# A change to a kernel

A Trainium2 kernel in raw Bass. Each change is traced through the code before it is run; then its result is given, and at the end why.

## The inputs

From the reference program:

~~~python
kernel_name = 'mk_sandwich_d1_jaxref_r8_332a55'
_drawn_inputs = setup_inputs
def setup_inputs(seed: int=0):
    np.random.seed(seed)
    _w = jnp.asarray
    def _L0_attn_setup():
        import jax, jax.numpy as jnp
        import numpy as np
        B, L, H, N2 = (8, 256, 128, 32)
        def s4_kernel(log_dt, C_re, C_im, log_A_re, A_im, L):
            dt = jnp.exp(log_dt)
            C = C_re + 1j * C_im
            A = -jnp.exp(log_A_re) + 1j * A_im
            dtA = A * dt[:, None]
            Ck = C * (jnp.exp(dtA) - 1.0) / A
            K = jnp.exp(dtA[:, :, None] * jnp.arange(L, dtype=jnp.float32))
            return 2.0 * jnp.einsum('hn,hnl->hl', Ck, K).real
        key = jax.random.key(seed)
        ks = jax.random.split(key, 8)
        return {'x': jax.random.normal(ks[0], (B, L, H), dtype=jnp.float32), 'log_dt': jax.random.uniform(ks[1], (H,), dtype=jnp.float32) * (np.log(0.1) - np.log(0.001)) + np.log(0.001), 'C_re': jax.random.normal(ks[2], (H, N2), dtype=jnp.float32), 'C_im': jax.random.normal(ks[3], (H, N2), dtype=jnp.float32), 'log_A_re': jax.random.normal(ks[4], (H, N2), dtype=jnp.float32), 'A_im': jnp.ones((H, N2), dtype=jnp.float32), 'D': jax.random.normal(ks[5], (H,), dtype=jnp.float32), 'W': jax.random.normal(ks[6], (2 * H, H), dtype=jnp.float32) * (1.0 / np.sqrt(H)), 'b': jax.random.normal(ks[7], (2 * H,), dtype=jnp.float32) * 0.01}
    _L0_attn_in = _L0_attn_setup()
    def _L0_ffn_setup():
        import jax, jax.numpy as jnp
        import numpy as np
        DIM = 128
        HIDDEN = 384
        SCALE = 1.0 / 127.0
        def _dequant(w_int, dtype):
            return w_int.astype(dtype) * jnp.asarray(SCALE, dtype)
        key = jax.random.key(seed)
        k_x, k_g, k_u, k_d = jax.random.split(key, 4)
        x = jax.random.normal(k_x, (4, 256, DIM), dtype=jnp.float32)
        w_gate = jax.random.randint(k_g, (HIDDEN, DIM), -127, 128, dtype=jnp.int32)
        w_up = jax.random.randint(k_u, (HIDDEN, DIM), -127, 128, dtype=jnp.int32)
        w_down = jax.random.randint(k_d, (DIM, HIDDEN), -127, 128, dtype=jnp.int32)
        return {'x': x, 'w_gate': w_gate, 'w_up': w_up, 'w_down': w_down}
    _L0_ffn_in = _L0_ffn_setup()
    _d = {'L0_attn_x': _L0_attn_in['x'], 'L0_attn_log_dt': _L0_attn_in['log_dt'], 'L0_attn_C_re': _L0_attn_in['C_re'], 'L0_attn_C_im': _L0_attn_in['C_im'], 'L0_attn_log_A_re': _L0_attn_in['log_A_re'], 'L0_attn_A_im': _L0_attn_in['A_im'], 'L0_attn_D': _L0_attn_in['D'], 'L0_attn_W': _L0_attn_in['W'], 'L0_attn_b': _L0_attn_in['b'], 'L0_ffn_w_gate': _L0_ffn_in['w_gate'], 'L0_ffn_w_up': _L0_ffn_in['w_up'], 'L0_ffn_w_down': _L0_ffn_in['w_down']}
    _x0 = _d['L0_attn_x']
    _d['L0_attn_x'] = jax.random.normal(jax.random.fold_in(jax.random.key(seed), 1), (8, 512, 128), dtype=_x0.dtype)
    del _x0
    return _d
def setup_inputs(seed=0):
    import zlib
    import numpy as np
    out = dict(_drawn_inputs(seed))
    spreads = {'L0_attn_A_im': (1.0, 0.2)}
    factors = {'L0_attn_b': 8.0}
    for name, (base, spread) in spreads.items():
        noise = np.random.default_rng([zlib.crc32(name.encode()), seed]).standard_normal(out[name].shape)
        drawn = base * np.exp(spread * noise) if base else spread * noise
        out[name] = jnp.asarray(drawn.astype(out[name].dtype))
    for name, factor in factors.items():
        out[name] = (out[name] * factor).astype(out[name].dtype)
    return out
~~~

## The kernel

This version passes the check below. Parts that the changes do not touch are left out, as marked.

~~~python
from contextlib import ExitStack
import numpy as np
import concourse.bass as bass
from concourse import mybir
B, L, H, N2 = 8, 512, 128, 32
HID = 384
P = 128
M = L // 2
MT = M // P
F = L
FT = F // P
T = L // P
J = HID // P
HQ = H // 2
NR = 32
NA = L // NR
NA1 = NA + 1
PAIR = 2
EPS = 1e-5
SCALE = 1.0 / 127.0
ROUND = 1.5 * 2.0**23
TWO_PI = 6.283185
UNIT = T * H
# ... lines 24 to 27 left out
ALU = mybir.AluOpType
ACT = mybir.ActivationFunctionType
def shape_constants():
# ... lines 31 to 41 left out
    gen = np.concatenate([np.tile(powers, (P, 1)), np.where(is_re, 0.25, 0.0), *signs, np.full((P, 1), np.pi / 2)], axis=1)
    out = {"fwd": fwd, "inv": inv, "rot": rot, "gen": gen, "ident": np.eye(P), "parts3": np.eye(3)}
    return {k: np.ascontiguousarray(v, dtype=np.float32) for k, v in out.items()}
def build(nc, d):
    es = ExitStack()
    with es:
        def sb(name, shape, dt=F32):
            return es.enter_context(nc.sbuf_tensor(name, shape, dt))
        def sem(name):
            return es.enter_context(nc.semaphore(name))
# ... lines 52 to 60 left out
        ident = sb("ident", [P, P])
# ... lines 62 to 82 left out
        nb3 = sb("nb3", [P, 2, T])
        vh = sb("vh", [P, 2, L], F32R)
        vl = sb("vl", [P, 2, L], F32R)
        wh = sb("wh", [P, 2 * HID], F32R)
        wl = sb("wl", [P, 2 * HID], F32R)
        GA, GB = HQ * NA1, HQ * NR
        pool_a = sb("pool_a", [P, 2 * GA + 2 * GA + GA])
# ... lines 90 to 110 left out
        kfold_t = pool_c[:, 4 * L:5 * L].rearrange("p (c t h) -> p c t h", c=2, t=MT)
        vbuf = pool_c[:, 0:2 * UNIT].rearrange("p (s t h) -> p s t h", s=2, t=T)
        sg = pool_c[:, 2 * UNIT:4 * UNIT].rearrange("p (s l) -> p s l", s=2)
        hb = pool_c[:, 4 * UNIT:10 * UNIT].rearrange("p (s j l) -> p s j l", s=2, j=J)
        bank = [es.enter_context(nc.psum_tensor(f"bank{i}", [P, 512], F32)) for i in range(8)]
        ssm_in, gen_in, fwd_in, inv_in, misc_in, ffn_in, setup_p, bias_step = (sem(n) for n in "ssm_in gen_in fwd_in inv_in misc_in ffn_in setup_p bias_step".split())
# ... lines 117 to 122 left out
        re_done, terms_p, im_done, eo_done, odd_out, y_done, gelu_done, z_done = (sem(n) for n in "re_done terms_p im_done eo_done odd_out y_done gelu_done z_done".split())
        tanh_done, t_done, tu_done, bn2, mv2_s, step2, rs2, w2_done = (sem(n) for n in "tanh_done t_done tu_done bn2 mv2_s step2 rs2 w2_done".split())
        x1_done, bn3, mv3_s, step3, rs3_s, v_done, vt_done, vh_done = (sem(n) for n in "x1_done bn3 mv3_s step3 rs3_s v_done vt_done vh_done".split())
        vl_done, gu_done, silu_done, h_done, dn_done, bn4, mv4, step4 = (sem(n) for n in "vl_done gu_done silu_done h_done dn_done bn4 mv4 step4".split())
        rs4, w4_done, o_done, stored = (sem(n) for n in "rs4 w4_done o_done stored".split())
        x_in = [sem(f"x_in{j}") for j in range(B // PAIR)]
        pow_a, pow_b = gen[:, 0:NA1], gen[:, NA1:NA1 + NR]
        PH = NA1 + NR
        def rows(ap, n):
            return ap.unsqueeze(1).to_broadcast([P, n, ap.shape[1]])
        def cols(ap, n):
            return ap.unsqueeze(2).to_broadcast([P, ap.shape[1], n])
        def seq(ap, b):
            return ap[:, bass.ds(b, 1), :, :].rearrange("p a t h -> p (a t) h")
        def tile_of(ap, b, t):
            return ap[:, bass.ds(b, 1), t, :].rearrange("p a h -> p (a h)")
        def spectrum(c, b):
            return spec[:, c, :, bass.ds(b, 1), :].rearrange("p f a h -> p (f a) h")
        def fold_pair(tt, j, done):
            b = slice(PAIR * j, PAIR * j + PAIR)
            for mt in range(MT):
                for c, op in ((0, ALU.add), (1, ALU.subtract)):
                    last = tt(fold[:, c, mt, b, :], u_tok[:, b, MT + mt, :], u_tok[:, b, mt, :], op)
            last.then_inc(done, 1)
        def fwd_bank(j, ft):
            return ft if j < 3 else (5, 6, 4, 7)[ft]
        def past(i, n):
            return not isinstance(i, int) or i >= n
        def unit_steps(eng, lo, hi, step):
            with eng.Fori(lo // 2, hi // 2) as k:
                step(2 * k, 0)
                step(2 * k + 1, 1)
        block = es.enter_context(nc.Block())
        @block.sync
        def _(sp):
            sp.dma_start(ssm[:], d["ssm"].rearrange("p (k h) -> p k h", k=5)).then_inc(ssm_in, 16)
            xd = d["x"].rearrange("b (t p) h -> p b t h", p=P)
            def load_x(j):
                for b in range(PAIR * j, PAIR * j + PAIR):
                    sp.dma_start(x_tok[:, b], xd[:, b]).then_inc(x_in[j], 16)
            load_x(0)
            sp.dma_start(gen[:], d["gen"]).then_inc(gen_in, 16)
            sp.dma_start(fwd[:], d["fwd"].rearrange("p (c t f) -> p c t f", c=2, t=MT)).then_inc(fwd_in, 16)
            load_x(1)
            sp.dma_start(bias3[:], d["b"]).then_inc(misc_in, 16)
            sp.dma_start(parts3[:], d["parts3"]).then_inc(misc_in, 16)
            sp.dma_start(ident[:], d["ident"]).then_inc(misc_in, 16)
            sp.dma_start(rot[:], d["rot"].rearrange("p (c t) -> p c t", c=3)).then_inc(misc_in, 16)
            sp.dma_start(d_col[:], d["d"]).then_inc(misc_in, 16)
            sp.dma_start(w_out[:], d["w"]).then_inc(misc_in, 16)
            load_x(2)
            sp.dma_start(w_int[:], d["ffn"]).then_inc(ffn_in, 16)
            load_x(3)
            sp.dma_start(inv[:], d["inv"].rearrange("p (c t m) -> p c t m", c=2, t=FT)).then_inc(inv_in, 16)
            od = d["out"].rearrange("b (t p) h -> p b t h", p=P)
            with sp.Fori(0, B) as i:
                sp.wait_ge(o_done, i + 1)
                sp.dma_start(od[:, bass.ds(i, 1)], x_tok[:, bass.ds(i, 1)]).then_inc(stored, 16)
            sp.wait_ge(stored, 16 * B)
        @block.gpsimd
        def _(pool):
# ... lines 184 to 189 left out
            pool.wait_ge(setup_p, 4)
            def rstd(n, mean_var, rs_, nb_, step, done):
                k = rs_.shape[1]
                tt(rs_, mean_var[:, :, 1], eps_t[:, 0:k], ALU.add).then_inc(step, 1)
                pool.wait_ge(step, 3 * n + 1)
                tt(rs_, rs_, half_neg[:, 0:k], ALU.pow).then_inc(step, 1)
                pool.wait_ge(step, 3 * n + 2)
                tt(nb_, mean_var[:, :, 0], rs_, ALU.mult).then_inc(step, 1)
                pool.wait_ge(step, 3 * n + 3)
                tt(nb_, zero_t[:, 0:k], nb_, ALU.subtract).then_inc(done, 1)
            def ln1_rstd(j):
                pool.wait_ge(ln1_mv, j + 1)
                if j >= 2:
                    pool.wait_ge(u_ready, j - 1)
                rstd(j, mv[:, j % 2], rs[:, j % 2], nb[:, j % 2], ln1_step, ln1_rs)
            def ln1_fold(j):
                pool.wait_ge(u_ready, j + 1)
                fold_pair(nc.gpsimd.tensor_tensor, j, fold_ready)
# ... lines 208 to 210 left out
            def s_op(out, a, b, op):
                count[0] += 1
                tt(out, a, b, op).then_inc(g_sm, 1)
            def s_wait():
                pool.wait_ge(g_sm, count[0])
# ... lines 216 to 225 left out
            s_wait()
            s_op(sm[12], sm[6], sm[7], ALU.add)
            s_op(sm[14], sm[9], sm[8], ALU.subtract)
            s_op(sm[15], sm[10], sm[11], ALU.add)
            s_wait()
            ln1_rstd(1)
            pool.wait_ge(g_recip, 1)
            s_op(sm[14], sm[14], sm[13], ALU.mult)
            s_op(sm[15], sm[15], sm[13], ALU.mult)
            pool.wait_ge(g_mag_a, 1)
            pool.wait_ge(g_sin_a, 2)
            er = mag_a[:, :, NA]
            sin_a = k_a.rearrange("p v (h k) -> p v h k", h=HQ)
            s_op(sm[4], er, sin_a[:, 1, :, NA], ALU.mult)
            s_op(sm[5], er, sin_a[:, 0, :, NA], ALU.mult)
            s_wait()
            nc.gpsimd.tensor_scalar(sm[4], sm[4], -1.0, None, ALU.add).then_inc(g_sm, 1)
            count[0] += 1
            s_wait()
            s_op(sm[6], sm[14], sm[4], ALU.mult)
            s_op(sm[7], sm[15], sm[5], ALU.mult)
            s_op(sm[8], sm[14], sm[5], ALU.mult)
            s_op(sm[9], sm[15], sm[4], ALU.mult)
            s_wait()
            tt(sm[16], sm[6], sm[7], ALU.add).then_inc(g_ck, 1)
            tt(sm[17], sm[8], sm[9], ALU.subtract).then_inc(g_ck, 1)
            ln1_rstd(2)
            ln1_fold(1)
            pool.wait_ge(g_mag_b, 1)
            pool.wait_ge(g_sin_b, 1)
            tt(b_mat, mag_b.rearrange("p (h r) -> p h r", h=HQ), k_b.rearrange("p (h r) -> p h r", h=HQ), ALU.mult).then_inc(g_b, 1)
            ln1_fold(2)
            ln1_rstd(3)
            pool.wait_ge(ffn_w, 1)
            pool.wait_ge(ffn_wh, 1)
            tt(wl[:], w_ffn[:, 0:2 * HID], wh[:].bitcast(F32), ALU.subtract).then_inc(ffn_wl, 1)
            ln1_fold(3)
            def product(i, s):
                pool.wait_ge(k_ready, 2)
                if past(i, 2):
                    pool.wait_ge(eo_done, i - 1)
                else:
                    pool.wait_ge(fwd_out, FT)
                if past(i, 1):
                    pool.wait_ge(im_done, i)
                tt(term_p[:, 0], spectrum(0, i), kspec[:, 1], ALU.mult).then_inc(terms_p, 1)
                tt(term_p[:, 1], spectrum(1, i), kspec[:, 0], ALU.mult).then_inc(terms_p, 1)
                pool.wait_ge(terms_p, 2 * i + 2)
                tt(yspec[:, s, 1], term_p[:, 0], term_p[:, 1], ALU.add).then_inc(im_done, 1)
            def rstd2(i, s):
                pool.wait_ge(mv2_s, i + 1)
                rstd(i, mv[:, s, 0:T], rs[:, s, 0:T], nb[:, s, 0:T], step2, rs2)
            def rstd3(i, s):
                pool.wait_ge(mv3_s, i + 1)
                rstd(i, mv3[:, s], rs3[:, s], nb3[:, s], step3, rs3_s)
            def rstd4(i, s):
                pool.wait_ge(mv4, i + 1)
                rstd(i, mv[:, s, 0:T], rs[:, s, 0:T], nb[:, s, 0:T], step4, rs4)
            product(0, 0)
            product(1, 1)
            pool.wait_ge(fwd_out, 2 * FT)
            product(2, 0)
            def step(i, s):
                rstd2(i - 2, s)
                product(i + 2, s)
            product(3, 1)
            pool.wait_ge(fwd_out, FT * (B // PAIR))
            pool.wait_ge(u_ready, B // PAIR)
            unit_steps(pool, 2, B - 2, step)
            rstd2(B - 4, 0)
            rstd2(B - 3, 1)
            rstd3(0, 0)
            rstd3(1, 1)
            rstd2(B - 2, 0)
            rstd2(B - 1, 1)
            def ffn_step(i, s):
                rstd3(i + 2, s)
                rstd4(i - 1, 1 - s)
            rstd3(2, 0)
            ffn_step(1, 1)
            unit_steps(pool, 2, B - 2, ffn_step)
            rstd4(B - 3, 1)
            rstd4(B - 2, 0)
            rstd4(B - 1, 1)
        @block.scalar
        def _(act):
            a = nc.scalar.activation
            act.wait_ge(ssm_in, 16)
# ... lines 314 to 317 left out
            def normalise(src, dst, rs_, nb_, done):
                n = rs_.shape[1]
                for t in range(n):
                    last = a(dst(t), src(t), ACT.Identity, scale=rs_[:, t:t + 1], bias=nb_[:, t:t + 1])
                last.then_inc(done, 1)
            def ln1_norm(j):
                act.wait_ge(ln1_rs, j + 1)
                normalise(lambda n: tile_of(x_tok, PAIR * j + n // T, n % T), lambda n: tile_of(u_tok, PAIR * j + n // T, n % T),
                          rs[:, j % 2], nb[:, j % 2], u_ready)
            def evacuate(j, lo=0, hi=FT):
                for ft in range(lo, hi):
                    act.wait_ge(fwd_done, FT * j + ft + 1)
                    a(spec[:, :, ft, PAIR * j:PAIR * j + PAIR, :], bank[fwd_bank(j, ft)][:].rearrange("p (c b h) -> p c b h", c=2, b=PAIR),
                      ACT.Copy).then_inc(fwd_out, 1)
            ln1_norm(0)
            act.wait_ge(gen_in, 16)
            act.wait_ge(g_tb, 1)
            a(t_b, t_b, ACT.Identity, bias=gen[:, PH:PH + 1]).then_inc(g_tb_phase, 1)
            act.wait_ge(g_arg_b, 1)
            a(mag_b, mag_b, ACT.Exp).then_inc(g_mag_b, 1)
            act.wait_ge(g_fa, 2)
            a(k_a[:, 0], k_a[:, 0], ACT.Sin, scale=TWO_PI).then_inc(g_sin_a, 1)
            a(k_a[:, 1], k_a[:, 1], ACT.Sin, scale=-TWO_PI, bias=gen[:, PH + 4:PH + 5]).then_inc(g_sin_a, 1)
            ln1_norm(1)
            act.wait_ge(g_fb, 1)
            a(k_b, k_b, ACT.Sin, scale=TWO_PI).then_inc(g_sin_b, 1)
            evacuate(0)
            ln1_norm(2)
            act.wait_ge(misc_in, 96)
            a(w_out[:, 0:H], w_out[:, 0:H], ACT.Copy, scale=0.5).then_inc(w_half, 1)
            act.wait_ge(ffn_in, 16)
            a(w_ffn[:], w_int[:], ACT.Copy, scale=SCALE).then_inc(ffn_w, 1)
            act.wait_ge(ffn_w, 1)
            a(wh[:], w_ffn[:, 0:2 * HID], ACT.Copy).then_inc(ffn_wh, 1)
            evacuate(1)
            for n in range(2):
                act.wait_ge(k2_done, n + 1)
                a(k2s[:, 16 * n:16 * n + 16, :], bank[4 + n][0:2 * NA, :].rearrange("p (h r) -> p h r", h=16),
                  ACT.Copy).then_inc(k2_out, 1)
            ln1_norm(3)
            evacuate(2, 0, 2)
            act.wait_ge(kt_done, 1)
            a(kfold_t.rearrange("p c t h -> p (c t h)"), bank[6][:], ACT.Copy).then_inc(kt_out, 1)
            evacuate(2, 2, 4)
            evacuate(3, 0, 2)
            def odd_copy(i, s):
                act.wait_ge(eo_done, i + 1)
                if past(i, 2):
                    act.wait_ge(y_done, i - 1)
                a(odd[:, s], bank[s][:, M:2 * M], ACT.Copy).then_inc(odd_out, 1)
            def gelu(i, s):
                act.wait_ge(y_done, i + 1)
                if past(i, 2):
                    act.wait_ge(z_done, i - 1)
                a(yact[:, s], ypre[:, s], ACT.Gelu).then_inc(gelu_done, 1)
            def tanh(i, s):
                act.wait_ge(z_done, i + 1)
                if past(i, 2):
                    act.wait_ge(t_done, i - 1)
                for k in range(2):
                    g = bank[2 + 2 * s + k][:].rearrange("p (t o) -> p t o", t=2)[:, :, H:2 * H]
                    last = a(th[:, s, 2 * k:2 * k + 2, :], g, ACT.Tanh, scale=0.5)
                last.then_inc(tanh_done, 1)
            def norm2(i, s):
                act.wait_ge(rs2, i + 1)
                normalise(lambda t: tbuf[:, s, t], lambda t: tbuf[:, s, t], rs[:, s, 0:T], nb[:, s, 0:T], w2_done)
            def norm3(i, s):
                act.wait_ge(rs3_s, i + 1)
                if past(i, 2):
                    act.wait_ge(vt_done, i - 1)
                normalise(lambda t: tile_of(x_tok, i, t), lambda t: vbuf[:, s, t], rs3[:, s], nb3[:, s], v_done)
            def norm4(i, s):
                act.wait_ge(rs4, i + 1)
                if past(i, 2):
                    act.wait_ge(o_done, i - 1)
                normalise(lambda t: bank[4 + s][:, H * t:H * t + H], lambda t: tbuf[:, s, t], rs[:, s, 0:T], nb[:, s, 0:T], w4_done)
            def v_high(i, s):
                act.wait_ge(vt_done, i + 1)
                if past(i, 2):
                    act.wait_ge(gu_done, J * i - J)
                a(vh[:, s], bank[6 + s][:], ACT.Copy).then_inc(vh_done, 1)
            def silu(i, s, j):
                n = J * i + j
                r = (J * s + j) % 2
                act.wait_ge(gu_done, n + 1)
                if past(n, 2):
                    act.wait_ge(h_done, n - 1)
                a(sg[:, r], bank[2 * r][:], ACT.Silu).then_inc(silu_done, 1)
            def step(i, s, older=True):
                odd_copy(i, s)
                gelu(i, s)
                tanh(i - 1, 1 - s)
                if older:
                    norm2(i - 2, s)
            odd_copy(0, 0)
            gelu(0, 0)
            evacuate(3, 2, 4)
            step(1, 1, older=False)
            unit_steps(act, 2, B - 2, step)
            step(B - 2, 0)
            norm3(0, 0)
            step(B - 1, 1)
            v_high(0, 0)
            norm2(B - 2, 0)
            silu(0, 0, 0)
            norm3(1, 1)
            tanh(B - 1, 1)
            norm2(B - 1, 1)
            def ffn_step(i, s, prev=True, more=2):
                if prev:
                    silu(i, s, 0)
                if more >= 1:
                    v_high(i + 1, 1 - s)
                silu(i, s, 1)
                if more >= 2:
                    norm3(i + 2, s)
                silu(i, s, 2)
                if prev:
                    norm4(i - 1, 1 - s)
            ffn_step(0, 0, prev=False)
            ffn_step(1, 1)
            unit_steps(act, 2, B - 2, ffn_step)
            ffn_step(B - 2, 0, more=1)
            ffn_step(B - 1, 1, more=0)
            norm4(B - 1, 1)
        @block.vector
        def _(dve):
            tt, ts, stt = nc.vector.tensor_tensor, nc.vector.tensor_scalar, nc.vector.scalar_tensor_tensor
            def moments(n, src, st_, mv_, bn, done):
                k = st_.shape[1]
                for t in range(k):
                    nc.vector.bn_stats(st_[:, t, :], src(t)).then_inc(bn, 1)
                dve.wait_ge(bn, n + k)
                nc.vector.memset(held[:], 0.0)
                for t in range(k):
                    last = nc.vector.bn_aggr(mv_[:, t, :], st_[:, t, :])
                last.then_inc(done, 1)
            def ln1_moments(j):
                dve.wait_ge(x_in[j], 16 * PAIR)
                if j >= 2:
                    dve.wait_ge(ln1_rs, j - 1)
                moments(PAIR * T * j, lambda n: tile_of(x_tok, PAIR * j + n // T, n % T), st[:, j % 2], mv[:, j % 2], ln1_bn, ln1_mv)
# ... lines 460 to 475 left out
            dve.wait_ge(g_ka, 1)
            tt(k_a[:, 0], t_a, k_a[:, 1], ALU.subtract).then_inc(g_fa, 1)
            dve.wait_ge(g_fa, 1)
            stt(k_a[:, 1], k_a[:, 0], -1.0, k_a[:, 0], ALU.mult, ALU.max).then_inc(g_fa, 1)
            dve.wait_ge(g_tb_phase, 1)
            ts(k_b, t_b, ROUND, -ROUND, ALU.add, ALU.add).then_inc(g_kb, 1)
            dve.wait_ge(g_kb, 1)
            tt(k_b, t_b, k_b, ALU.subtract).then_inc(g_fb, 1)
            ln1_moments(2)
            dve.wait_ge(g_mag_a, 1)
# ... lines 486 to 506 left out
            def b_op(ins):
                bcount[0] += 1
                ins.then_inc(bias_step, 1)
                dve.wait_ge(bias_step, bcount[0])
            dve.wait_ge(g_b, 1)
            b_op(ts(bias3[:, 0:H], bias3[:, 0:H], 0.5, None, ALU.mult))
            b_op(nc.vector.tensor_copy(bias_b[:, 0], bias3[:]))
            b_op(tt(bias_w[:, 0], bias3[:], bias_b[:, 0], ALU.subtract))
            b_op(nc.vector.tensor_copy(bias_b[:, 1], bias_w[:, 0]))
            for n in range(2, 4):
                dve.wait_ge(k2_done, n + 1)
                nc.vector.tensor_copy(k2s[:, 16 * n:16 * n + 16, :],
                                      bank[4 + n][0:2 * NA, :].rearrange("p (h r) -> p h r", h=16)).then_inc(k2_out, 1)
            b_op(tt(bias_w[:, 1], bias_w[:, 0], bias_b[:, 1], ALU.subtract))
            b_op(ts(bias_w[:, 2], bias3[:], parts3[:, 0:1], None, ALU.mult))
            b_op(stt(bias_w[:, 3], bias_w[:, 0], parts3[:, 1:2], bias_w[:, 2], ALU.mult, ALU.add))
# ... lines 523 to 531 left out
            for q in range(2):
                high = kqv[:, q, NA // 2:NA, :]
                low = kqv[:, q, 0:NA // 2, :][:, ::-1, ::-1]
                for c, op in ((0, ALU.add), (1, ALU.subtract)):
                    tt(kfold[:, c, q].rearrange("p (a r) -> p a r", r=NR), high, low, op).then_inc(k_folded, 1)
            dve.wait_ge(kf_done, 1)
# ... lines 538 to 540 left out
            for c, k in ((0, 2), (1, 0)):
# ... lines 542 to 545 left out
                last.then_inc(k_ready, 1)
            def product(i, s):
                if past(i, 2):
                    dve.wait_ge(eo_done, i - 1)
                else:
                    dve.wait_ge(fwd_out, FT)
                    dve.wait_ge(k_ready, 2)
                tt(term[:, s, 0], spectrum(0, i), kspec[:, 0], ALU.mult).then_inc(terms, 1)
                tt(term[:, s, 1], spectrum(1, i), kspec[:, 1], ALU.mult).then_inc(terms, 1)
                dve.wait_ge(terms, 2 * i + 2)
                tt(yspec[:, s, 0], term[:, s, 0], term[:, s, 1], ALU.subtract).then_inc(re_done, 1)
            def unfold(i, s):
                dve.wait_ge(odd_out, i + 1)
                if past(i, 2):
                    dve.wait_ge(gelu_done, i - 1)
                tt(ypre[:, s, M:L], bank[s][:, 0:M], odd[:, s], ALU.add)
                tt(ypre[:, s, 0:M], bank[s][:, 0:M], odd[:, s], ALU.subtract).then_inc(y_done, 1)
            def gated(i, s):
                dve.wait_ge(tanh_done, i + 1)
                if past(i, 2):
                    dve.wait_ge(x1_done, i - 1)
                for k in range(2):
                    a_ = bank[2 + 2 * s + k][:].rearrange("p (t o) -> p t o", t=2)[:, :, 0:H]
                    last = stt(tbuf[:, s, 2 * k:2 * k + 2, :], th[:, s, 2 * k:2 * k + 2, :], 1.0, a_, ALU.add, ALU.mult)
                last.then_inc(t_done, 1)
            def add_u(i, s):
                dve.wait_ge(t_done, i + 1)
                tt(tbuf[:, s], tbuf[:, s], seq(u_tok, i), ALU.add).then_inc(tu_done, 1)
            def moments2(i, s):
                dve.wait_ge(tu_done, i + 1)
                moments(T * i, lambda t: tbuf[:, s, t], st[:, s, 0:T], mv[:, s, 0:T], bn2, mv2_s)
            def add_x(i, s):
                dve.wait_ge(w2_done, i + 1)
                tt(seq(x_tok, i), seq(x_tok, i), tbuf[:, s], ALU.add).then_inc(x1_done, 1)
            def moments3(i, s):
                dve.wait_ge(x1_done, i + 1)
                moments(T * i, lambda t: tile_of(x_tok, i, t), st3[:, s], mv3[:, s], bn3, mv3_s)
            def v_low(i, s):
                dve.wait_ge(vh_done, i + 1)
                tt(vl[:, s], bank[6 + s][:], vh[:, s].bitcast(F32), ALU.subtract).then_inc(vl_done, 1)
            def hidden(i, s, j):
                n = J * i + j
                r = (J * s + j) % 2
                dve.wait_ge(silu_done, n + 1)
                if j == 0 and past(i, 2):
                    dve.wait_ge(dn_done, i - 1)
                tt(hb[:, s, j], sg[:, r], bank[2 * r + 1][:], ALU.mult).then_inc(h_done, 1)
            def moments4(i, s):
                dve.wait_ge(dn_done, i + 1)
                moments(T * i, lambda t: bank[4 + s][:, H * t:H * t + H], st[:, s, 0:T], mv[:, s, 0:T], bn4, mv4)
            def add_out(i, s):
                dve.wait_ge(w4_done, i + 1)
                tt(seq(x_tok, i), seq(x_tok, i), tbuf[:, s], ALU.add).then_inc(o_done, 1)
            def step(i, s, older=True, more=True):
                unfold(i, s)
                if more:
                    product(i + 2, s)
                gated(i - 1, 1 - s)
                add_u(i - 1, 1 - s)
                moments2(i - 1, 1 - s)
                if older:
                    add_x(i - 2, s)
            product(0, 0)
            product(1, 1)
            unfold(0, 0)
            dve.wait_ge(fwd_out, 2 * FT)
            product(2, 0)
            step(1, 1, older=False)
            dve.wait_ge(fwd_out, FT * (B // PAIR))
            unit_steps(dve, 2, B - 2, step)
            step(B - 2, 0, more=False)
            moments3(0, 0)
            moments3(1, 1)
            step(B - 1, 1, more=False)
            v_low(0, 0)
            hidden(0, 0, 0)
            add_x(B - 2, 0)
            gated(B - 1, 1)
            add_u(B - 1, 1)
            moments2(B - 1, 1)
            def ffn_step(i, s, prev=True, more=2):
                if prev:
                    hidden(i, s, 0)
                if more >= 2:
                    moments3(i + 2, s)
                if more >= 1:
                    v_low(i + 1, 1 - s)
                hidden(i, s, 1)
                if prev:
                    moments4(i - 1, 1 - s)
                else:
                    add_x(B - 1, 1)
                hidden(i, s, 2)
                if prev:
                    add_out(i - 1, 1 - s)
            ffn_step(0, 0, prev=False)
            ffn_step(1, 1)
            unit_steps(dve, 2, B - 2, ffn_step)
            ffn_step(B - 2, 0, more=1)
            ffn_step(B - 1, 1, more=0)
            moments4(B - 1, 1)
            add_out(B - 1, 1)
        @block.tensor
        def _(pe):
            mm = nc.tensor.matmul
            pe.wait_ge(fwd_in, 16)
            def forward(j, ft):
                if ft == 0:
                    pe.wait_ge(fold_ready if j else fold0_ready, max(j, 1))
                if j == 1 or j == 2:
                    pe.wait_ge(fwd_out, FT * (j - 1) + ft + 1)
                if j == 3:
                    pe.wait_ge(*((kq_out, 2), (kt_out, 1), (k_ready, 2), (k_ready, 2))[ft])
                for c in range(2):
                    for mt in range(MT):
                        last = mm(bank[fwd_bank(j, ft)][:, PAIR * H * c:PAIR * H * (c + 1)], fwd[:, c, mt, P * ft:P * ft + P],
                                  fold[:, c, mt, PAIR * j:PAIR * j + PAIR, :].rearrange("p b h -> p (b h)"),
                                  start=(mt == 0), stop=(mt == MT - 1))
# ... lines 664 to 670 left out
            for h in range(HQ):
                last = mm(bank[4 + h // 16][0:2 * NA, NR * (h % 16):NR * (h % 16) + NR], p_mat[:, h, :], b_mat[:, h, :],
                          start=True, stop=True)
                if h % 16 == 15:
                    last.then_inc(k2_done, 1)
            pe.wait_ge(misc_in, 96)
            pe.wait_ge(k2_out, 4)
            for r in range(NR):
                last = nc.tensor.transpose(bank[4 + r // 16][0:HQ, 2 * NA * (r % 16):2 * NA * (r % 16) + 2 * NA],
                                           k2s[:, :, r], ident[0:2 * NA, 0:2 * NA])
                if r % 16 == 15:
                    last.then_inc(kq_done, 1)
# ... lines 683 to 685 left out
            for c in range(2):
                for mt in range(MT):
                    for q in range(2):
                        n = (c * MT + mt) * 2 + q
                        last = nc.tensor.transpose(bank[6][:, HQ * n:HQ * n + HQ], kfold[:, c, q, P * mt:P * mt + P],
                                                   ident[0:HQ, 0:HQ])
            last.then_inc(kt_done, 1)
            forward(2, 2)
            pe.wait_ge(kt_out, 1)
            for c in range(2):
                for ft in range(FT):
                    for mt in range(MT):
                        last = mm(bank[4 + 3 * c][:, H * ft:H * ft + H], fwd[:, c, mt, P * ft:P * ft + P], kfold_t[:, c, mt, :],
                                  start=(mt == 0), stop=(mt == MT - 1))
                last.then_inc(kf_done, 1)
# ... lines 701 to 703 left out
            def inverse(i, s):
                pe.wait_ge(re_done, i + 1)
                if past(i, 2):
                    pe.wait_ge(y_done, i - 1)
                else:
                    pe.wait_ge(fwd_out, 2 * FT + i + 1)
                for c in range(2):
                    if c == 1:
                        pe.wait_ge(im_done, i + 1)
                    for ft in range(FT):
                        last = mm(bank[s][:, M * c:M * c + M], yspec[:, s, c, ft, :], inv[:, c, ft, :],
                                  start=(ft == 0), stop=(ft == FT - 1))
                last.then_inc(eo_done, 1)
            def linear(i, s):
                pe.wait_ge(gelu_done, i + 1)
                if past(i, 2):
                    pe.wait_ge(t_done, i - 1)
                for t in range(T):
                    o = bank[2 + 2 * s + t // 2][:, 2 * H * (t % 2):2 * H * (t % 2) + 2 * H]
                    mm(o, ones3[:], bias_b[:, 2], start=True, stop=False)
                    last = mm(o, yact[:, s, P * t:P * t + P], w_out[:], start=False, stop=True)
                last.then_inc(z_done, 1)
            def turn_v(i, s):
                pe.wait_ge(v_done, i + 1)
                if past(i, 2):
                    pe.wait_ge(vl_done, i - 1)
                for t in range(T):
                    last = nc.tensor.transpose(bank[6 + s][:, P * t:P * t + P], vbuf[:, s, t, :], ident[:])
                last.then_inc(vt_done, 1)
            def gate_up(i, s, j):
                n = J * i + j
                r = (J * s + j) % 2
                if j == 0:
                    pe.wait_ge(vl_done, i + 1)
                if past(n, 2):
                    pe.wait_ge(h_done, n - 1)
                for k in range(2):
                    o = slice(HID * k + P * j, HID * k + P * j + P)
                    mm(bank[2 * r + k][:], wh[:, o], vh[:, s, :], start=True, stop=False)
                    mm(bank[2 * r + k][:], wh[:, o], vl[:, s, :], start=False, stop=False)
                    last = mm(bank[2 * r + k][:], wl[:, o], vh[:, s, :], start=False, stop=True)
                last.then_inc(gu_done, 1)
            def down(i, s):
                pe.wait_ge(h_done, J * i + J)
                if past(i, 2):
                    pe.wait_ge(w4_done, i - 1)
                for t in range(T):
                    for j in range(J):
                        last = mm(bank[4 + s][:, H * t:H * t + H], hb[:, s, j, P * t:P * t + P],
                                  w_ffn[:, 2 * HID + H * j:2 * HID + H * j + H], start=(j == 0), stop=(j == J - 1))
                last.then_inc(dn_done, 1)
# ... lines 755 to 761 left out
            pe.wait_ge(setup_p, 4)
            def step(i, s):
                inverse(i + 1, 1 - s)
                linear(i, s)
            step(0, 0)
            pe.wait_ge(fwd_out, 4 * FT)
            step(1, 1)
            unit_steps(pe, 2, B - 2, step)
            pe.wait_ge(ffn_wl, 1)
            step(B - 2, 0)
            turn_v(0, 0)
            pe.wait_ge(y_done, B)
            gate_up(0, 0, 0)
            linear(B - 1, 1)
            def ffn_step(i, s, prev=True, more=True):
                if prev:
                    gate_up(i, s, 0)
                if more:
                    turn_v(i + 1, 1 - s)
                gate_up(i, s, 1)
                if prev:
                    down(i - 1, 1 - s)
                gate_up(i, s, 2)
            ffn_step(0, 0, prev=False)
            pe.wait_ge(t_done, B)
            ffn_step(1, 1)
            unit_steps(pe, 2, B - 2, ffn_step)
            ffn_step(B - 2, 0)
            ffn_step(B - 1, 1, more=False)
            down(B - 1, 1)
def kernel(L0_attn_x, L0_attn_log_dt, L0_attn_C_re, L0_attn_C_im, L0_attn_log_A_re, L0_attn_A_im, L0_attn_D,
           L0_attn_W, L0_attn_b, L0_ffn_w_gate, L0_ffn_w_up, L0_ffn_w_down):
    import concourse.bacc as bacc
    from concourse.bass_utils import run_bass_kernel_spmd
    def spread(p):
        q = np.asarray(p).reshape(2, HQ, N2).transpose(0, 2, 1)
        return np.stack([q, q], axis=1).reshape(P, HQ)
    x = np.asarray(L0_attn_x)
    log_dt = np.broadcast_to(np.asarray(L0_attn_log_dt)[:, None], (H, N2))
# ... lines 801 to 809 left out
    arrays.update(shape_constants())
    nc = bacc.Bacc("TRN2", target_bir_lowering=False, num_devices=1)
    arrays = {f"in_{k}": np.ascontiguousarray(v) for k, v in arrays.items()}
    d = {k[3:]: nc.dram_tensor(k, v.shape, mybir.dt.from_np(v.dtype), kind="ExternalInput").ap() for k, v in arrays.items()}
    d["out"] = nc.dram_tensor("out", (B, L, H), F32, kind="ExternalOutput").ap()
    build(nc, d)
    got = run_bass_kernel_spmd(nc, [arrays], core_ids=[0]).results[0]["out"]
    return np.concatenate([got[:, M - 1::-1], got[:, M:]], axis=1)
~~~

## The check

Each version is built for the chip and then run in the instruction-level simulator with its race detector on. The run must end, and the outputs must be finite and agree with the reference within bounds. A version can fail by a data race, a semaphore race, a deadlock, NaN or inf, wrong values, a read of memory that it has not written, or a refusal by the build. The simulator fills memory that was never written with NaN and refuses most reads of bytes that still belong to an earlier tile.

## Change 1, to the kernel above

~~~diff
--- before.py
+++ after.py
@@ -146,6 +146,9 @@
             last.then_inc(done, 1)
         def fwd_bank(j, ft):
             return ft if j < 3 else (5, 6, 4, 7)[ft]
+        GATE_UP = ((0, 6), (1, 7))
+        def turn_bank(i, s):
+            return bank[6 + s] if isinstance(i, int) and i < 2 else bank[2 + s]
         def past(i, n):
             return not isinstance(i, int) or i >= n
         def unit_steps(eng, lo, hi, step):
@@ -232,6 +235,7 @@
             pool.wait_ge(g_recip, 1)
             s_op(sm[14], sm[14], sm[13], ALU.mult)
             s_op(sm[15], sm[15], sm[13], ALU.mult)
+            ln1_fold(1)
             pool.wait_ge(g_mag_a, 1)
             pool.wait_ge(g_sin_a, 2)
             er = mag_a[:, :, NA]
@@ -250,7 +254,6 @@
             tt(sm[16], sm[6], sm[7], ALU.add).then_inc(g_ck, 1)
             tt(sm[17], sm[8], sm[9], ALU.subtract).then_inc(g_ck, 1)
             ln1_rstd(2)
-            ln1_fold(1)
             pool.wait_ge(g_mag_b, 1)
             pool.wait_ge(g_sin_b, 1)
             tt(b_mat, mag_b.rearrange("p (h r) -> p h r", h=HQ), k_b.rearrange("p (h r) -> p h r", h=HQ), ALU.mult).then_inc(g_b, 1)
@@ -292,16 +295,16 @@
             pool.wait_ge(fwd_out, FT * (B // PAIR))
             pool.wait_ge(u_ready, B // PAIR)
             unit_steps(pool, 2, B - 2, step)
+            rstd3(0, 0)
+            rstd3(1, 1)
             rstd2(B - 4, 0)
             rstd2(B - 3, 1)
-            rstd3(0, 0)
-            rstd3(1, 1)
             rstd2(B - 2, 0)
+            rstd3(2, 0)
             rstd2(B - 1, 1)
             def ffn_step(i, s):
                 rstd3(i + 2, s)
                 rstd4(i - 1, 1 - s)
-            rstd3(2, 0)
             ffn_step(1, 1)
             unit_steps(pool, 2, B - 2, ffn_step)
             rstd4(B - 3, 1)
@@ -333,12 +336,12 @@
             act.wait_ge(gen_in, 16)
             act.wait_ge(g_tb, 1)
             a(t_b, t_b, ACT.Identity, bias=gen[:, PH:PH + 1]).then_inc(g_tb_phase, 1)
+            ln1_norm(1)
             act.wait_ge(g_arg_b, 1)
             a(mag_b, mag_b, ACT.Exp).then_inc(g_mag_b, 1)
             act.wait_ge(g_fa, 2)
             a(k_a[:, 0], k_a[:, 0], ACT.Sin, scale=TWO_PI).then_inc(g_sin_a, 1)
             a(k_a[:, 1], k_a[:, 1], ACT.Sin, scale=-TWO_PI, bias=gen[:, PH + 4:PH + 5]).then_inc(g_sin_a, 1)
-            ln1_norm(1)
             act.wait_ge(g_fb, 1)
             a(k_b, k_b, ACT.Sin, scale=TWO_PI).then_inc(g_sin_b, 1)
             evacuate(0)
@@ -388,21 +391,19 @@
                 normalise(lambda t: tile_of(x_tok, i, t), lambda t: vbuf[:, s, t], rs3[:, s], nb3[:, s], v_done)
             def norm4(i, s):
                 act.wait_ge(rs4, i + 1)
-                if past(i, 2):
-                    act.wait_ge(o_done, i - 1)
                 normalise(lambda t: bank[4 + s][:, H * t:H * t + H], lambda t: tbuf[:, s, t], rs[:, s, 0:T], nb[:, s, 0:T], w4_done)
             def v_high(i, s):
                 act.wait_ge(vt_done, i + 1)
                 if past(i, 2):
                     act.wait_ge(gu_done, J * i - J)
-                a(vh[:, s], bank[6 + s][:], ACT.Copy).then_inc(vh_done, 1)
+                a(vh[:, s], turn_bank(i, s)[:], ACT.Copy).then_inc(vh_done, 1)
             def silu(i, s, j):
                 n = J * i + j
                 r = (J * s + j) % 2
                 act.wait_ge(gu_done, n + 1)
                 if past(n, 2):
                     act.wait_ge(h_done, n - 1)
-                a(sg[:, r], bank[2 * r][:], ACT.Silu).then_inc(silu_done, 1)
+                a(sg[:, r], bank[GATE_UP[r][0]][:], ACT.Silu).then_inc(silu_done, 1)
             def step(i, s, older=True):
                 odd_copy(i, s)
                 gelu(i, s)
@@ -414,31 +415,40 @@
             evacuate(3, 2, 4)
             step(1, 1, older=False)
             unit_steps(act, 2, B - 2, step)
-            step(B - 2, 0)
+            odd_copy(B - 2, 0)
+            gelu(B - 2, 0)
+            tanh(B - 3, 1)
             norm3(0, 0)
-            step(B - 1, 1)
+            odd_copy(B - 1, 1)
+            gelu(B - 1, 1)
             v_high(0, 0)
+            norm3(1, 1)
+            tanh(B - 2, 0)
+            norm2(B - 4, 0)
+            tanh(B - 1, 1)
+            silu(0, 0, 0)
+            norm2(B - 3, 1)
+            silu(0, 0, 1)
+            v_high(1, 1)
             norm2(B - 2, 0)
-            silu(0, 0, 0)
-            norm3(1, 1)
-            tanh(B - 1, 1)
+            silu(0, 0, 2)
+            norm3(2, 0)
             norm2(B - 1, 1)
-            def ffn_step(i, s, prev=True, more=2):
-                if prev:
-                    silu(i, s, 0)
+            def ffn_step(i, s, older=True, more=2):
+                silu(i, s, 0)
+                silu(i, s, 1)
                 if more >= 1:
                     v_high(i + 1, 1 - s)
-                silu(i, s, 1)
+                if older:
+                    norm4(i - 2, s)
                 if more >= 2:
                     norm3(i + 2, s)
                 silu(i, s, 2)
-                if prev:
-                    norm4(i - 1, 1 - s)
-            ffn_step(0, 0, prev=False)
-            ffn_step(1, 1)
+            ffn_step(1, 1, older=False)
             unit_steps(act, 2, B - 2, ffn_step)
             ffn_step(B - 2, 0, more=1)
             ffn_step(B - 1, 1, more=0)
+            norm4(B - 2, 0)
             norm4(B - 1, 1)
         @block.vector
         def _(dve):
@@ -582,24 +592,23 @@
                 moments(T * i, lambda t: tile_of(x_tok, i, t), st3[:, s], mv3[:, s], bn3, mv3_s)
             def v_low(i, s):
                 dve.wait_ge(vh_done, i + 1)
-                tt(vl[:, s], bank[6 + s][:], vh[:, s].bitcast(F32), ALU.subtract).then_inc(vl_done, 1)
+                tt(vl[:, s], turn_bank(i, s)[:], vh[:, s].bitcast(F32), ALU.subtract).then_inc(vl_done, 1)
             def hidden(i, s, j):
                 n = J * i + j
                 r = (J * s + j) % 2
                 dve.wait_ge(silu_done, n + 1)
                 if j == 0 and past(i, 2):
                     dve.wait_ge(dn_done, i - 1)
-                tt(hb[:, s, j], sg[:, r], bank[2 * r + 1][:], ALU.mult).then_inc(h_done, 1)
+                tt(hb[:, s, j], sg[:, r], bank[GATE_UP[r][1]][:], ALU.mult).then_inc(h_done, 1)
             def moments4(i, s):
                 dve.wait_ge(dn_done, i + 1)
                 moments(T * i, lambda t: bank[4 + s][:, H * t:H * t + H], st[:, s, 0:T], mv[:, s, 0:T], bn4, mv4)
             def add_out(i, s):
                 dve.wait_ge(w4_done, i + 1)
                 tt(seq(x_tok, i), seq(x_tok, i), tbuf[:, s], ALU.add).then_inc(o_done, 1)
-            def step(i, s, older=True, more=True):
+            def step(i, s, older=True):
                 unfold(i, s)
-                if more:
-                    product(i + 2, s)
+                product(i + 2, s)
                 gated(i - 1, 1 - s)
                 add_u(i - 1, 1 - s)
                 moments2(i - 1, 1 - s)
@@ -613,36 +622,46 @@
             step(1, 1, older=False)
             dve.wait_ge(fwd_out, FT * (B // PAIR))
             unit_steps(dve, 2, B - 2, step)
-            step(B - 2, 0, more=False)
             moments3(0, 0)
             moments3(1, 1)
-            step(B - 1, 1, more=False)
+            unfold(B - 2, 0)
+            gated(B - 3, 1)
+            add_u(B - 3, 1)
+            moments2(B - 3, 1)
+            unfold(B - 1, 1)
             v_low(0, 0)
+            add_x(B - 4, 0)
+            gated(B - 2, 0)
+            add_u(B - 2, 0)
+            moments2(B - 2, 0)
             hidden(0, 0, 0)
-            add_x(B - 2, 0)
+            add_x(B - 3, 1)
             gated(B - 1, 1)
             add_u(B - 1, 1)
+            hidden(0, 0, 1)
+            moments3(2, 0)
             moments2(B - 1, 1)
-            def ffn_step(i, s, prev=True, more=2):
-                if prev:
-                    hidden(i, s, 0)
+            v_low(1, 1)
+            hidden(0, 0, 2)
+            add_x(B - 2, 0)
+            def ffn_step(i, s, older=True, more=2):
+                hidden(i, s, 0)
                 if more >= 2:
                     moments3(i + 2, s)
+                hidden(i, s, 1)
                 if more >= 1:
                     v_low(i + 1, 1 - s)
-                hidden(i, s, 1)
-                if prev:
-                    moments4(i - 1, 1 - s)
+                if older:
+                    add_out(i - 2, s)
                 else:
                     add_x(B - 1, 1)
+                moments4(i - 1, 1 - s)
                 hidden(i, s, 2)
-                if prev:
-                    add_out(i - 1, 1 - s)
-            ffn_step(0, 0, prev=False)
-            ffn_step(1, 1)
+            ffn_step(1, 1, older=False)
             unit_steps(dve, 2, B - 2, ffn_step)
             ffn_step(B - 2, 0, more=1)
             ffn_step(B - 1, 1, more=0)
+            add_out(B - 2, 0)
             moments4(B - 1, 1)
             add_out(B - 1, 1)
         @block.tensor
@@ -728,7 +747,7 @@
                 if past(i, 2):
                     pe.wait_ge(vl_done, i - 1)
                 for t in range(T):
-                    last = nc.tensor.transpose(bank[6 + s][:, P * t:P * t + P], vbuf[:, s, t, :], ident[:])
+                    last = nc.tensor.transpose(turn_bank(i, s)[:, P * t:P * t + P], vbuf[:, s, t, :], ident[:])
                 last.then_inc(vt_done, 1)
             def gate_up(i, s, j):
                 n = J * i + j
@@ -739,9 +758,9 @@
                     pe.wait_ge(h_done, n - 1)
                 for k in range(2):
                     o = slice(HID * k + P * j, HID * k + P * j + P)
-                    mm(bank[2 * r + k][:], wh[:, o], vh[:, s, :], start=True, stop=False)
-                    mm(bank[2 * r + k][:], wh[:, o], vl[:, s, :], start=False, stop=False)
-                    last = mm(bank[2 * r + k][:], wl[:, o], vh[:, s, :], start=False, stop=True)
+                    mm(bank[GATE_UP[r][k]][:], wh[:, o], vh[:, s, :], start=True, stop=False)
+                    mm(bank[GATE_UP[r][k]][:], wh[:, o], vl[:, s, :], start=False, stop=False)
+                    last = mm(bank[GATE_UP[r][k]][:], wl[:, o], vh[:, s, :], start=False, stop=True)
                 last.then_inc(gu_done, 1)
             def down(i, s):
                 pe.wait_ge(h_done, J * i + J)
@@ -770,19 +789,19 @@
             pe.wait_ge(ffn_wl, 1)
             step(B - 2, 0)
             turn_v(0, 0)
+            linear(B - 1, 1)
             pe.wait_ge(y_done, B)
             gate_up(0, 0, 0)
-            linear(B - 1, 1)
-            def ffn_step(i, s, prev=True, more=True):
-                if prev:
-                    gate_up(i, s, 0)
+            turn_v(1, 1)
+            gate_up(0, 0, 1)
+            gate_up(0, 0, 2)
+            def ffn_step(i, s, more=True):
+                gate_up(i, s, 0)
+                gate_up(i, s, 1)
                 if more:
                     turn_v(i + 1, 1 - s)
-                gate_up(i, s, 1)
-                if prev:
-                    down(i - 1, 1 - s)
+                down(i - 1, 1 - s)
                 gate_up(i, s, 2)
-            ffn_step(0, 0, prev=False)
             pe.wait_ge(t_done, B)
             ffn_step(1, 1)
             unit_steps(pe, 2, B - 2, ffn_step)
~~~

### Trace

1. The diff, in order.
 - Helpers: `GATE_UP = ((0, 6), (1, 7))`; `turn_bank` gives bank 6+s for integer i < 2, else 2+s.
 - Pool: `ln1_fold(1)` moves up before `g_mag_a`; `rstd3(0,0)` and `rstd3(1,1)` go before `rstd2(B-4)`; `rstd3(2,0)` goes before `rstd2(B-1)`.
 - ACT: `ln1_norm(1)` moves up before `g_arg_b`; `norm4` loses its `o_done` wait; `v_high` and `silu` take new banks; the join and FFN schedules are rewritten and norm4 lags by two.
 - DVE: `v_low` and `hidden` take new banks; the join and FFN orders are rewritten; `product` is now unconditional in `step`.
 - PE: `turn_v` and `gate_up` take new banks; `linear(B-1,1)` comes before `gate_up(0,0,0)`; `turn_v(1,1)` sits between `gate_up(0,0,0)` and `gate_up(0,0,1)`.

2. Setup moves. `ln1_norm(1)` waits `ln1_rs` >= 2, which comes from Pool's `ln1_rstd(1)`. That call precedes `g_recip`, `g_mag_a` and `g_sin_a` in Pool's program. `ln1_fold(1)` waits `u_ready` >= 2, now incremented before ACT's `g_arg_b` wait. No printed wait closes a cycle. Pool's lines 216 to 225, DVE's 460 to 475 and the buffer overlays are left out, so nothing more is claimed there.

3. Can the join deadlock, with B = 8? ACT's `gelu(6)` needs `y_done` 7, from `unfold(6,0)`, which DVE reaches after moments3(0) and (1). `odd_copy(7)` needs `eo_done` 8, from PE's `inverse(7,1)`, which needs `y_done` 6 from the loop. `linear(7,1)` needs `gelu_done` 8 and `t_done` 6; `gated(5,1)` supplies the latter before `unfold(7,1)`. `add_x(4,0)` needs `w2_done` 5; Pool's `rstd2(4,0)` and ACT's `norm2(4,0)` follow values already available. `silu(0,0,0)` needs `gu_done` 1, whose `y_done` 8 and `vl_done` 1 precede it. `norm2(6,0)` needs moments2(6), placed before DVE's `hidden(0,0,0)`. Each wait has a producer that runs earlier, so no cycle.

4. Does dropping `o_done` from `norm4` expose tbuf? `norm4(i,s)` waits `rs4` >= i+1, hence `mv4` >= i+1. DVE's `add_out(i-2,s)` stands in ffn_step(i), while `moments4(i,s)` stands in ffn_step(i+1). For i=2, add_out(0,0) precedes moments4(2,0) in strict FIFO order, and moments4's own waits and results come later. For norm4(0,0), `add_x(6,0)` precedes moments4(0,0). At the tail, add_out(6,0) precedes moments4(7,1), on different slots anyway. The slot is free.

5. Statistics buffers. moments2(6,0) rewrites mv slot 0 after `add_x(4,0)` has waited `w2_done` 5, which implies rstd2(4) and norm2(4) are done. moments2(7,1) follows `add_x(5,1)` likewise. moments3(2,0) rewrites mv3 slot 0 after `hidden(0,0,1)`, whose chain includes norm3(0,0). Closed.

6. Steady banks. In the loop, unit i has s = i % 2, and `turn_bank` gives 2 or 3, separate from GATE_UP's 0, 6, 1, 7 and down's 4, 5. In ffn_step(1,1), turn_v(2,0) writes bank 2; `pe.wait_ge(t_done, B)` puts it after tanh and gated. For middle i=4, turn_v(5,1) writes bank 3 after `vl_done` >= 4, hence after v_low(3,1). For last i=7 there is no turn; down(6,0) uses bank 4 after `w4_done` >= 5. The loop variable is not an int, and it denotes units at or above 2 there, so producer and readers pick the same bank.

7. First units: turn_v(0,0) writes bank 6. gate_up(0,0,0) has n=0, r=0 and writes banks 0 and 6. It waits `vl_done` >= 1, so v_high(0,0) and v_low(0,0) have finished with bank 6. `y_done` >= 8 frees bank 0. Closed.

8. turn_v(1,1) then writes bank 7. The next PE work is gate_up(0,0,1): n=1, r=(0+1)%2=1, banks `GATE_UP[1]` = 1 and 7. Which wait keeps unit 1's transposed v in bank 7 until v_high(1,1) and v_low(1,1) have read it? `if j == 0: pe.wait_ge(vl_done, i + 1)` is skipped because j=1. `if past(n, 2)` is false because n=1. No wait is issued. The matmul with `start=True` into bank 7 overwrites all 512 columns of the transpose; the Trainium skill's TensorE page says matmuls start and complete in program order.

9. Could the readers still come first? ACT's order is `silu(0,0,0)`, `norm2(B-3,1)`, `silu(0,0,1)`, `v_high(1,1)`. silu(0,0,1) waits `gu_done` >= 2, the increment on gate_up(0,0,1)'s last matmul. v_high(1,1) is therefore always after the overwrite. This is not an unordered write and read: the order is fixed, and the content is wrong. `a(vh[:, s], turn_bank(i, s)[:], ACT.Copy)` copies unit 0's up projection for hidden block 1 into vh[:,1].

10. Downstream: v_low(1,1) subtracts vh from the same bank 7, giving the small residual of that up projection. The next PE write to bank 7 is gate_up(1,1,0) (n=3, r=1), with `vl_done` >= 2 and `h_done` >= 2, so both bad reads and hidden(0,0,1) finish first. gate_up(0,0,2) has r=0 and touches 0 and 6 after `h_done` >= 1. Unit 1's gate and up matmuls then run on finite but wrong data, and its FFN result, normalised by norm4(1,1), is added to x_tok. Everything is written memory and finite; batch 1 of the output is wrong on every schedule.

11. A side effect: hidden(0,0,1) on DVE reads bank 7 after `silu_done` 2, and v_high(1,1) on ACT may read bank 7 at the same time. The Trainium skill's PSUM page says that two engines reading one bank and quadrant at once also collide on hardware. Both are reads with no write open between them, and DVE has `add_x(B-3,1)`, gated and add_u ahead of hidden(0,0,1), so overlap is possible rather than certain. A detector that counts read pairs might name this as a bank conflict.

12. Weighing: the certain fault is the overwritten transpose of unit 1 in bank 7. Its accesses are ordered by `gu_done`, so no unordered write remains to report. No deadlock, semaphore fault or unwritten read was found in the printed lines. The read-read overlap on bank 7 is the only route to a race verdict and is less likely. The forecast is finite but wrong values.

Verdict before the run: it gives wrong values (chance of passing: 3 in 100).

### Result

The version failed with a data race.

~~~text
PsumBankConflict: PSUM bank conflict (core 0): DVE READ(bank7) and the earlier Activation READ(bank7) both use PSUM bank 7, partitions 0-31, and nothing orders them: the earlier instruction is Activation instruction #130 and engine DVE is only synchronized with Activation instructions through #129.
Prior Instruction I-699 : ACT Activation wait:S[vt_done]>=2 out=[dt.float32r@vh_set+512:[[1024, 128], [1, 512]]] in=[dt.float32@bank7_set:[[512, 128], [1, 512]], 0, 1, 0] func=ActivationFunctionType.Copy  update:S[vh_done]++1
Current Instruction I-1347 : DVE TensorTensor wait:S[silu_done]>=2 out=[dt.float32@pool_c_set+2560:[[6144, 128], [1, 512]]] in=[dt.float32@pool_c_set+1536:[[6144, 128], [1, 512]], dt.float32@bank7_set:[[512, 128], [1, 512]]] op=AluOpType.mult  update:S[h_done]++1
~~~

## Trying a fix

Steps 8, 9 and 11 hold: I-699 is `v_high(1, 1)`, I-1347 is `hidden(0, 0, 1)`, both on bank 7 after `gate_up(0, 0, 1)` replaced unit 1's transpose. Unit 1 needs another bank: bank 3, once `t_done` reaches 7. Ordering the two reads alone would leave wrong values.

~~~diff
--- before.py
+++ after.py
@@ -149,5 +149,5 @@
         GATE_UP = ((0, 6), (1, 7))
         def turn_bank(i, s):
-            return bank[6 + s] if isinstance(i, int) and i < 2 else bank[2 + s]
+            return bank[6 + s] if isinstance(i, int) and i < 1 else bank[2 + s]
         def past(i, n):
             return not isinstance(i, int) or i >= n
@@ -793,4 +793,5 @@
             pe.wait_ge(y_done, B)
             gate_up(0, 0, 0)
+            pe.wait_ge(t_done, B - 1)
             turn_v(1, 1)
             gate_up(0, 0, 1)
~~~

Unit 1 moves to bank 3, outside GATE_UP and `down`. Bank 3's last readers, `tanh(6)` and `gated(6)`, finish by `t_done` 7, and neither needs PE work after `gate_up(0, 0, 0)`, so the new wait has a producer. `turn_v(3, 1)` reuses bank 3 only after `vl_done` 2. The remaining risk is a second fault hidden in the reordered setup or the left-out overlays; the printed join and FFN orders recount clean. Chance of passing: 87 in 100.

The patched version passed the check.

The run confirms that with unit 1's transpose in bank 3 and the `t_done` 7 wait the version passes; neither hunk was tested alone, and the patched version was not run on a chip. It cures the fault: the pair and the overwrite share no bank now. It gives up any overlap of `turn_v(1, 1)` and `gate_up(0, 0, 1)` with the work before `gated(6, 0)` finishes. Untried: bank 7 could stay for unit 1 if ACT's `v_high(1, 1)` stood before `silu(0, 0, 1)`, DVE's `v_low(1, 1)` stood before `hidden(0, 0, 1)`, and `gate_up(0, 0, 1)` waited for `vl_done` 2.

## Why change 1 failed

The deciding rule, in the message and on the Trainium skill's PSUM page, is that two engines on one bank and quadrant need an order, reads against reads included. Before change 1, turns had banks 6 and 7 and gate/up had 0 to 3, so `hidden` and `v_high` never shared a bank.

A chip could be harmed: that page gives `PSUM_COLLISION` and wrong read data when the reads overlap. The overwritten transpose would be wrong without any overlap.

The trace in hindsight. Step 11 found the exact pair, and its words "so overlap is possible rather than certain" are true of time on a chip. Step 12 is where the trace goes wrong: it calls the pair "less likely" to give a race verdict, as if that verdict depended on the two reads coinciding in time. The check asks whether anything orders them, and the printed code decides that: DVE's first wait for `vh_done` >= 2 is in `v_low(1,1)`, after `hidden(0,0,1)`, and nothing that ACT or PE waits for before `v_high(1,1)` needs `hidden(0,0,1)`. The pair is unordered on every schedule.

Its "no unordered write remains to report" is true but does not clear a pair of reads, and it ranked wrong values first. The race detector stops the run at the conflict, before outputs are compared.

Steps 8 and 9, on the overwrite, hold against the code, though no run shows the values. The patched version removes both faults at once, so its pass does not separate them.

To carry over. When a change reassigns PSUM banks, list every pair of accesses by two different engines to one bank and quadrant, reads against reads included, and require an order between them, by a direct wait or through a chain of waits. The detector reports a missing order, however far apart in time the accesses seem.
